# Macaron block: fp4 feed-forwards around a gated complex scan layer

A Trainium2 kernel in raw Bass, and a series of changes to it. Each change is traced through the code, then its result is given.

The kernel runs a feed-forward half, an attention-like scan layer and a second feed-forward half over 16 token tiles, held as 8 pairs and 4 chunks of 512 tokens. Each engine has its own program in one block: sync moves data, the tensor engine transposes and multiplies into eight PSUM banks, the scalar engine evaluates activations, and GpSimd and the vector engine share the elementwise work. `ffn(first)` is a software pipeline over pairs with two slots per buffer, and the scan layer runs per pair and then per chunk. PSUM banks are reused by several phases, so bank 7 serves both `DOWN` and `A_OUT[2]`, and bank 5 serves `HT`, `A_QK`, `A_OUT[0]` and `A_OUT[3]`. Nearly all order between engines, and between dependent instructions of one engine, comes from counting semaphores.

## The inputs

The reference program's inputs, by name, type and shape:

~~~text
L0_attn_x: float32 [8, 256, 128]
L0_attn_gamma: float32 [128]
L0_attn_wq: float32 [128, 128]
L0_attn_wk: float32 [128, 128]
L0_attn_wv: float32 [128, 128]
L0_attn_wa: float32 [128, 256]
L0_attn_wg: float32 [128, 128]
L0_attn_wo: float32 [128, 128]
L0_ffn_w_gate: float32 [352, 128]
L0_ffn_w_up: float32 [352, 128]
L0_ffn_w_down: float32 [128, 352]
~~~

## The kernel

This version passes the check below. Parts that the changes do not touch are left out, as marked.

~~~python
from contextlib import ExitStack
import concourse.bass as bass
import numpy as np
from concourse import mybir
ALU = mybir.AluOpType
ACT = mybir.ActivationFunctionType
AX = mybir.AxisListType
F32 = mybir.dt.float32
BF16 = mybir.dt.bfloat16
P = 128
BANK = 512
BLOCK = 16
EPS = 1e-5
SIXTH = float(np.float32(1.0 / 6.0))
SCALE_MIN = 1e-12
TIE_DOWN = 1.0 + 2.0 ** -22
SQUARE_SCALE = float(2.0 ** 11 / np.sqrt(6.0))
MAGIC = float(2 ** 15 * round(4.0 / 3.0 * 2 ** 22 / 2 ** 15))
TO_INTEGER = float(1.5 * 2 ** 23)
TINY = 1e-18
def wait(eng, sem, value):
    if isinstance(value, int) and value <= 0:
        return
    eng.wait_ge(sem, value)
def macaron(nc, x, gamma, wq, wk, wv, wa, wg, wo, w_gate, w_up, w_down, out):
    B, N, D = x.shape
    I = w_gate.shape[0]
    assert D == P and N == 2 * P
    TILES = B * N // P
    PAIRS = TILES // 2
    XB = 2 * D // BLOCK
    HB = 2 * I // BLOCK
    PD = 2 * D
    PI = 2 * I
    CH = [(c, min(P, I - c)) for c in range(0, I, P)]
    NCH = len(CH)
    GU_COLS = 2 * NCH * D
    W_COLS = GU_COLS + I
    REST = CH[-1][1]
    LOADS = 4
    TL = TILES // LOADS
    CHUNK = BANK
    CHUNKS = B * N // CHUNK
    SEQS = CHUNK // N
    CHUNK_TILES = CHUNK // P
    x_v = x.rearrange("b (s p) d -> p (b s) d", p=P)
    out_v = out.rearrange("b (s p) d -> p (b s) d", p=P)
    with ExitStack() as ctx:
        def sb(name, shape, dt=F32):
            return ctx.enter_context(nc.sbuf_tensor(name, shape, dt))
        def sem(name):
            return ctx.enter_context(nc.semaphore(name))
        psum = ctx.enter_context(nc.psum_tensor("psum", [P, 8, BANK], F32))
# ... lines 54 to 101 left out
        L = B * N
# ... lines 103 to 121 left out
        GATE, UP, XT, HT, DOWN = 0, 2, 4, 5, 7
        A_RI, A_QK, A_VG = (0, 3), (1, 5), (2, 6)
        A_XT = 4
        A_OUT = (5, 6, 7, 5)
# ... lines 126 to 225 left out
        attn_added = sem("attn_added")
        def wait_apart(eng, sem, value):
            eng.wait_ge(consts, 1)
            eng.wait_ge(sem, value)
        def there(k):
            return not isinstance(k, int) or 0 <= k < PAIRS
        def steps(eng, first, step):
            for k in range(2):
                step(first + k, k, k)
            with eng.Fori((first + 2) // 2, (first + PAIRS - 2) // 2) as j:
                for s in range(2):
                    step(2 * j + s, 2 * j + (s - first), s)
            for k in range(PAIRS - 2, PAIRS + 2):
                step(first + k, k, k % 2)
        def blocks(ap, n):
            return ap.rearrange("p (b k) -> p b k", k=BLOCK)
        def spread(ap, n):
            return ap.unsqueeze(2).to_broadcast([P, n, BLOCK])
        def deferred(i):
            return isinstance(i, int) and i >= PAIRS - 2
        block = ctx.enter_context(nc.Block())
        @block.sync
        def _(sp):
            for n in range(LOADS):
                sp.dma_start(x_tok[:, n * TL:(n + 1) * TL, :], x_v[:, n * TL:(n + 1) * TL, :]).then_inc(x_in[n], 16)
                if n == 0:
                    sp.dma_start(w_raw[:, NCH * D:(2 * NCH - 1) * D].rearrange("p (c k) -> p c k", k=D),
                                 w_up[0:(NCH - 1) * P, :].rearrange("(c p) k -> p c k", p=P)).then_inc(w_in, 16)
                    sp.dma_start(w_raw[0:REST, (2 * NCH - 1) * D:2 * NCH * D], w_up[(NCH - 1) * P:I, :]).then_inc(w_in, 16)
            sp.dma_start(gamma_col[:, :], gamma.rearrange("(p o) -> p o", o=1)).then_inc(gamma_in, 16)
            for n, w in enumerate((wq, wk, wv, wg)):
                sp.dma_start(proj_raw[:, 2 + n, :], w).then_inc(proj_in, 16)
            sp.dma_start(proj_raw[:, 0:2, :], wa.rearrange("k (c n) -> k c n", c=2)).then_inc(proj_in, 16)
            sp.dma_start(wo_sb[:, :], wo).then_inc(proj_in, 16)
            with sp.Fori(0, PAIRS) as i:
                sp.wait_ge(ffn_added, PAIRS + 3 + i)
                sp.dma_start(out_v[:, bass.ds(2 * i, 2), :], x_tok[:, bass.ds(2 * i, 2), :]).then_inc(out_done, 16)
            sp.wait_ge(out_done, 16 * PAIRS)
        @block.tensor
        def _(pe):
# ... lines 266 to 280 left out
            def turn_h(i, slot):
                pe.wait_ge(h_fp4ed, i + 1)
                pe.wait_ge(h_T_ready, i + 1)
                for t in range(2):
                    for c, (at, n) in enumerate(CH):
                        mm = nc.tensor.transpose(psum[0:n, HT + t, c * P:(c + 1) * P],
                                                 h_fp4[:, slot, t * I + at:t * I + at + n], ident[:, :])
                mm.then_inc(h_turned, 1)
            def down_mm(i, slot):
                pe.wait_ge(h_T_ready, i + 2)
# ... lines 291 to 297 left out
            def ffn(first):
                def step(i, k, slot):
                    if there(k + 1):
                        turn_x(i + 1, 1 - slot)
                    if there(k - 2):
                        turn_h(i - 2, slot)
                    if there(k + 1):
                        gate_up_mm(i + 1, 1 - slot, 0)
                    if there(k - 2):
                        down_mm(i - 2, slot)
                    if there(k + 1):
                        gate_up_mm(i + 1, 1 - slot, 1)
                    if first > 0 and isinstance(k, int) and k == 1:
                        pe.wait_ge(attn_added, CHUNKS)
                    if first == 0 and isinstance(k, int) and k == PAIRS - 2:
                        turn_a(0, 0)
                    if first == 0 and isinstance(k, int) and k == PAIRS - 1:
                        pe.wait_ge(proj_ready, 1)
                        project(0, 0)
                    if first == 0 and isinstance(k, int) and k == PAIRS:
                        turn_a(1, 1)
                turn_x(first, 0)
                if first == 0:
                    pe.wait_ge(w_ready, 2)
                else:
                    pe.wait_ge(kv_ready, PAIRS)
                    pe.wait_ge(q_gate_ready, PAIRS)
                for t in range(2):
                    gate_up_mm(first, 0, t)
                if first == 0:
                    turn_down_weights()
                    pe.wait_ge(w_ready, 4)
                    pe.wait_ge(ht_pad, 1)
                else:
                    project_out(2)
                    project_out(3)
                steps(pe, first, step)
            def turn_down_weights():
                pe.wait_ge(w_fp4ed, 2)
                for c, (at, n) in enumerate(CH):
                    mm = nc.tensor.transpose(psum[0:n, DOWN, c * P:(c + 1) * P],
                                             w_raw[:, GU_COLS + at:GU_COLS + at + n], ident[:, :])
                mm.then_inc(w_turned, 1)
            def turn_a(i, slot):
                pe.wait_ge(a_normed, 2 * i + 2)
                wait(pe, a_T_ready, i)
                for t in range(2):
                    at = (2 * i + t) * D
                    mm = nc.tensor.transpose(psum[:, A_XT, t * P:(t + 1) * P], a_norm[:, at:at + D], ident[:, :])
                mm.then_inc(a_turned, 1)
            def project(i, slot):
# ... lines 349 to 352 left out
                wait(pe, y_half_ready, i - 1)
                wait(pe, gate_ready, i - 1)
                wait(pe, kv_ready, i - 1)
                for bank, half, w in ((A_RI, 0, 0), (A_RI, 1, 1), (A_QK, 0, 2), (A_QK, 1, 3), (A_VG, 0, 4), (A_VG, 1, 5)):
                    mm = nc.tensor.matmul(psum[:, bank[slot], half * N:(half + 1) * N], proj_w[:, w, :],
                                          a_T[:, slot, :], start=True, stop=True)
                mm.then_inc(projected, 1)
            def project_out(c):
                pe.wait_ge(y_ready, c + 1)
                wait(pe, attn_added, c - 2)
                for t in range(CHUNK_TILES):
                    at = c * CHUNK + t * P
                    mm = nc.tensor.matmul(psum[:, A_OUT[c], t * D:(t + 1) * D], y_out[:, at:at + P], wo_sb[:, :],
                                          start=True, stop=True)
                mm.then_inc(attn_out, 1)
# ... lines 368 to 376 left out
            for i in range(1, PAIRS):
                project(i, i % 2)
                if i == 1:
                    turn_a(2, 0)
                if i + 2 < PAIRS:
                    turn_a(i + 2, i % 2)
            pe.wait_ge(kv_ready, PAIRS)
            pe.wait_ge(gate_ready, PAIRS)
            project_out(0)
            project_out(1)
            ffn(PAIRS)
        @block.scalar
        def _(act):
            def square_weights(n, a, b):
                act.wait_ge(w_valued, n)
                nc.scalar.activation(w_sq[:, a:b], w_raw[:, a:b], ACT.Square, scale=SQUARE_SCALE).then_inc(w_squared, 1)
            def turned_weights():
                act.wait_ge(w_turned, 1)
                nc.scalar.copy(gate_T[:, :], psum[:, GATE, 0:I]).then_inc(w_ready, 1)
                act.wait_ge(w_turned, 2)
                nc.scalar.copy(up_T[:, :], psum[:, GATE + 1, 0:I]).then_inc(w_ready, 1)
            def down_weights():
                act.wait_ge(w_turned, 3)
                nc.scalar.copy(down_T[:, 0:NCH - 1, :], psum[:, DOWN, 0:(NCH - 1) * P].rearrange("p (c n) -> p c n", n=D)
                               ).then_inc(w_ready, 1)
                nc.scalar.copy(down_T[0:REST, NCH - 1, :], psum[0:REST, DOWN, (NCH - 1) * P:NCH * P]).then_inc(w_ready, 1)
            def copy_a(i, slot):
                act.wait_ge(a_turned, i + 1)
                wait(act, projected, i - 1)
                nc.scalar.copy(a_T[:, slot, :], psum[:, A_XT, 0:PD]).then_inc(a_T_ready, 1)
            def silu_of_gate(slot):
                nc.scalar.activation(gate[:, slot, :], psum[:, A_VG[slot], N:2 * N], ACT.Silu).then_inc(gate_ready, 1)
            def take(i, slot):
                act.wait_ge(projected, i + 1)
                wait(act, kv_ready, i - 1)
                wait(act, q_gate_ready, i - 1)
                wait(act, radius2_ready, i - 1)
                nc.scalar.copy(qk[:, slot, :, :].rearrange("p h n -> p (h n)"), psum[:, A_QK[slot], :]).then_inc(qk_copied, 1)
                nc.scalar.activation(a_sq[:, slot, :, :].rearrange("p h n -> p (h n)"), psum[:, A_RI[slot], :],
                                     ACT.Square).then_inc(a_squared, 1)
                if not deferred(i):
                    silu_of_gate(slot)
            def norm_x(i, k, slot, first):
                if slot == 0:
                    wait_apart(act, norm_ready, k + 2 if first == 0 else k + 2 + 2 * (CHUNKS + PAIRS))
                for t in range(2):
                    at = bass.ds(2 * k + t, 1)
                    nc.scalar.activation(x_norm[:, slot, t * D:(t + 1) * D], x_tok[:, at, :].rearrange("p a b -> p (a b)"),
                                         ACT.Identity, scale=norm_scale[:, at], bias=norm_shift[:, at]
                                         ).then_inc(x_normed, 1)
            def square_x(i, slot):
                act.wait_ge(x_valued, i + 1)
                nc.scalar.activation(x_sq[:, slot, :], x_val[:, slot, :], ACT.Square,
                                     scale=SQUARE_SCALE).then_inc(x_squared, 1)
            def copy_x(i, slot):
                act.wait_ge(x_turned, i + 1)
                wait(act, gate_up, 2 * i - 2)
                nc.scalar.copy(x_T[:, slot, :], xT_ps).then_inc(x_T_ready, 1)
            def silu_gate(i, slot):
                act.wait_ge(gate_up, 2 * i + 2)
                nc.scalar.activation(silu[:, slot, :, :], gate_ps, ACT.Silu).then_inc(silu_ready, 1)
            def square_h(i, slot):
                act.wait_ge(h_valued, i + 1)
                nc.scalar.activation(h_sq[:, slot, :], h_val[:, slot, :], ACT.Square,
                                     scale=SQUARE_SCALE).then_inc(h_squared, 1)
            def copy_h(i, slot):
                act.wait_ge(h_turned, i + 3)
                act.wait_ge(down_ready, i + 1)
                nc.scalar.copy(h_T[:, slot, :, :, :].rearrange("p t c k -> p t (c k)"), hT_ps).then_inc(h_T_ready, 1)
            def ffn(first):
                def step(i, k, slot):
                    if there(k + 2):
                        norm_x(i + 2, k + 2, slot, first)
                    if there(k + 1):
                        copy_x(i + 1, 1 - slot)
                    if there(k - 1):
                        square_h(i - 1, 1 - slot)
                    if there(k - 2):
                        copy_h(i - 2, slot)
                    if there(k + 2):
                        square_x(i + 2, slot)
                    if there(k + 1):
                        silu_gate(i + 1, 1 - slot)
                    if first == 0 and isinstance(k, int) and k == PAIRS - 2:
                        copy_a(0, 0)
                    if first == 0 and isinstance(k, int) and k == PAIRS:
                        take(0, 0)
                        copy_a(1, 1)
                norm_x(first, 0, 0, first)
                norm_x(first + 1, 1, 1, first)
                if first == 0:
                    square_weights(1, 0, GU_COLS)
                square_x(first, 0)
                square_x(first + 1, 1)
                if first == 0:
                    turned_weights()
                copy_x(first, 0)
                if first == 0:
                    square_weights(2, GU_COLS, W_COLS)
                silu_gate(first, 0)
                if first == 0:
                    down_weights()
                steps(act, first, step)
# ... lines 480 to 487 left out
            copy_a(3, 1)
            take(1, 1)
            with act.Fori(1, PAIRS // 2 - 1) as j:
                i = 2 * j
                for s in range(2):
                    take(i + s, s)
                    copy_a(i + s + 2, s)
            def root(c):
                act.wait_ge(radius2_ready, 2 * c + 2)
                r = radius[:, c * CHUNK:(c + 1) * CHUNK]
                nc.scalar.activation(r, r, ACT.Sqrt).then_inc(radius_ready, 1)
            root(0)
            root(1)
            take(PAIRS - 2, 0)
            root(2)
            take(PAIRS - 1, 1)
            root(3)
            act.wait_ge(consts, 4)
            for c in range(CHUNKS):
                at = bass.ds(c * CHUNK, CHUNK)
                act.wait_ge(denom_ready, c + 1)
                nc.scalar.activation(recip[:, at], denom[:, at], ACT.Ln, bias=tiny[:, 0:1]).then_inc(log_ready, 1)
            for c in range(CHUNKS):
                at = bass.ds(c * CHUNK, CHUNK)
                act.wait_ge(log_ready, c + 1)
                nc.scalar.activation(recip[:, at], recip[:, at], ACT.Exp, scale=-1.0).then_inc(recip_ready, 1)
            for c in range(CHUNKS):
                at = bass.ds(c * CHUNK, CHUNK)
                act.wait_ge(tangent_ready, c + 1)
                nc.scalar.activation(turns[:, at], tangent[:, at], ACT.Arctan, scale=-2.0).then_inc(atan_ready, 1)
                act.wait_ge(denom_ready, c + 1)
                nc.scalar.activation(radius[:, at], radius[:, at], ACT.Tanh, scale=0.5).then_inc(tanh_ready, 1)
            act.wait_ge(kv_ready, PAIRS)
            act.wait_ge(q_gate_ready, PAIRS - 2)
            silu_of_gate(0)
            silu_of_gate(1)
            for c in range(CHUNKS):
                at = bass.ds(c * CHUNK, CHUNK)
                act.wait_ge(frac_ready, c + 1)
                nc.scalar.activation(cosine[:, at], turns[:, at], ACT.Abs).then_inc(abs_ready, 1)
                nc.scalar.activation(sine[:, at], turns[:, at], ACT.Sin, scale=float(2 * np.pi)).then_inc(sin_ready, 1)
                act.wait_ge(abs_ready, c + 1)
                nc.scalar.activation(cosine[:, at], cosine[:, at], ACT.Sin, scale=float(-2 * np.pi),
                                     bias=half_pi[:, 0:1]).then_inc(cos_ready, 1)
            ffn(PAIRS)
        @block.gpsimd
        def _(pool):
            def layer_norm_scale(c, first):
                n = CHUNK_TILES
                at = slice(c * n, (c + 1) * n)
                count = c + 1 if first == 0 else CHUNKS + PAIRS + c + 1
                turned = c + 1 if first == 0 else CHUNKS + c + 1
                pool.wait_ge(varied, turned * n)
                nc.gpsimd.tensor_scalar(norm_sq[:, at], mean_var[:, at, 1], EPS, None, ALU.add).then_inc(norm_squared, 1)
                nc.gpsimd.tensor_scalar(norm_shift[:, at], mean_var[:, at, 0], -1.0, None, ALU.mult).then_inc(mean_turned, 1)
                pool.wait_ge(norm_squared, count)
                nc.gpsimd.tensor_tensor(norm_scale[:, at], norm_sq[:, at], minus_half[:, 0:n], ALU.pow).then_inc(norm_ready, 1)
                pool.wait_ge(mean_turned, turned)
                pool.wait_ge(norm_ready, 2 * count - 1)
                nc.gpsimd.tensor_tensor(norm_shift[:, at], norm_shift[:, at], norm_scale[:, at], ALU.mult
                                        ).then_inc(norm_ready, 1)
            def value_x(i, slot):
                pool.wait_ge(x_inverse, i + 1)
                nc.gpsimd.tensor_tensor(blocks(x_val[:, slot, :], XB), blocks(x_norm[:, slot, :], XB),
                                        spread(x_inv[:, slot, :], XB), ALU.mult).then_inc(x_valued, 1)
            def fp4_x(i, slot):
                pool.wait_ge(x_rounded, i + 1)
                wait(pool, x_turned, i - 1)
                nc.gpsimd.tensor_tensor(blocks(x_fp4[:, slot, :], XB), blocks(x_round[:, slot, :], XB),
                                        spread(x_nscale[:, slot, :], XB), ALU.mult).then_inc(x_fp4ed, 1)
            def value_h(i, slot):
                pool.wait_ge(h_inverse, i + 1)
                nc.gpsimd.tensor_tensor(blocks(h_val[:, slot, :], HB), blocks(hid[:, slot, :], HB),
                                        spread(h_inv[:, slot, :], HB), ALU.mult).then_inc(h_valued, 1)
            def fp4_h(i, slot):
                pool.wait_ge(h_rounded, i + 1)
                pool.wait_ge(h_turned, i + 1)
                nc.gpsimd.tensor_tensor(blocks(h_fp4[:, slot, :], HB), blocks(h_round[:, slot, :], HB),
                                        spread(h_nscale[:, slot, :], HB), ALU.mult).then_inc(h_fp4ed, 1)
            def attn_norm_scale(i, slot, varied):
                at = bass.ds(2 * i, 2)
                wait_apart(pool, pair_varied[0], varied)
                wait_apart(pool, pair_varied[1], varied)
                nc.gpsimd.tensor_scalar(pair_sq[:, slot, :], pair_mean_var[:, slot, :, 1], D + EPS, EPS * EPS,
                                        ALU.mult, ALU.add).then_inc(norm_squared, 1)
                nc.gpsimd.tensor_copy(mean[:, at], pair_mean_var[:, slot, :, 0]).then_inc(norm_ready, 1)
                pool.wait_ge(norm_squared, i + (CHUNKS + 1))
                nc.gpsimd.tensor_tensor(norm_scale[:, at], pair_sq[:, slot, :], minus_half[:, 0:2], ALU.pow
                                        ).then_inc(norm_ready, 1)
            def ffn(first):
                def step(i, k, slot):
                    if there(k + 2):
                        value_x(i + 2, slot)
                    if there(k):
                        value_h(i, slot)
                    if there(k + 2):
                        fp4_x(i + 2, slot)
                    if there(k - 1):
                        fp4_h(i - 1, 1 - slot)
                    if there(k - 2) and first == 0:
                        attn_norm_scale(i - 2, slot, i + 1)
                    if first > 0 and isinstance(k, int) and k < 2:
                        layer_norm_scale(2 + k, PAIRS)
                for s in range(2):
                    value_x(first + s, s)
                if first > 0:
                    layer_norm_scale(1, PAIRS)
                for s in range(2):
                    fp4_x(first + s, s)
                if first == 0:
                    for c in range(1, CHUNKS):
                        layer_norm_scale(c, 0)
                    pool.wait_ge(gamma_in, 16)
                    nc.gpsimd.tensor_scalar(gamma_s[:, :], gamma_col[:, :], float(np.float32(np.sqrt(D))), None, ALU.mult
                                            ).then_inc(gamma_ready, 1)
                steps(pool, first, step)
            nc.gpsimd.memset(warm[:, :], 0.0).then_inc(warm_zero, 1)
            nc.gpsimd.memset(ident[:, :], 0.0).then_inc(ident_zero, 1)
            nc.gpsimd.memset(minus_half[:, :], -0.5).then_inc(consts, 1)
            nc.gpsimd.memset(half_pi[:, :], float(np.pi / 2)).then_inc(consts, 1)
            nc.gpsimd.memset(tiny[:, :], TINY).then_inc(consts, 1)
            nc.gpsimd.memset(zeros[:, :], 0.0).then_inc(consts, 1)
            pool.wait_ge(ident_zero, 1)
            nc.gpsimd.affine_select(out=ident[:, :], in_=ident[:, :], compare_op=ALU.not_equal, fill=1.0,
                                    base=0, pattern=[[-1, P]], channel_multiplier=1).then_inc(ident_ready, 1)
            pool.wait_ge(consts, 1)
            layer_norm_scale(0, 0)
            ffn(0)
            def square_sum(i, slot):
                at = bass.ds(i * N, N)
                pool.wait_ge(a_squared, i + 1)
                nc.gpsimd.tensor_tensor(radius[:, at], a_sq[:, slot, 0, :], a_sq[:, slot, 1, :], ALU.add
                                        ).then_inc(radius2_ready, 1)
            def gate_q(i, slot):
                at = bass.ds(i * N, N)
                pool.wait_ge(qk_copied, i + 1)
                pool.wait_ge(gate_ready, i + 1)
                nc.gpsimd.tensor_tensor(q_gate[:, at], qk[:, slot, 0, :], gate[:, slot, :], ALU.mult
                                        ).then_inc(q_gate_ready, 1)
            with pool.Fori(0, PAIRS // 2 - 1) as j:
                i = 2 * j
                for s in range(2):
                    square_sum(i + s, s)
                    gate_q(i + s, s)
            square_sum(PAIRS - 2, 0)
            square_sum(PAIRS - 1, 1)
            for c in range(CHUNKS):
                at = bass.ds(c * CHUNK, CHUNK)
                pool.wait_ge(recip_ready, c + 1)
                pool.wait_ge(y_half_ready, 2 * c + 2)
                nc.gpsimd.tensor_tensor(y_half[:, at], y_half[:, at], recip[:, at], ALU.mult).then_inc(t0_ready, 1)
            for c in range(CHUNKS):
                at = bass.ds(c * CHUNK, CHUNK)
                pool.wait_ge(atan_ready, c + 1)
                nc.gpsimd.tensor_scalar(turns[:, at], turns[:, at], float(1.0 / np.pi), 0.0, ALU.mult, ALU.add
                                        ).then_inc(turn_ready, 1)
            gate_q(PAIRS - 2, 0)
            gate_q(PAIRS - 1, 1)
            def turn_kv(c):
                at = bass.ds(c * CHUNK, CHUNK)
                pool.wait_ge(sin_ready, c + 1)
                nc.gpsimd.tensor_tensor(y_half[:, at], kv[:, at], sine[:, at], ALU.mult).then_inc(kv_turned, 1)
                pool.wait_ge(cos_ready, c + 1)
                nc.gpsimd.tensor_tensor(denom[:, at], kv[:, at], cosine[:, at], ALU.mult).then_inc(kv_turned, 1)
            def sine_back(c):
                at = bass.ds(c * CHUNK, CHUNK)
                pool.wait_ge(scanned, 2 * c + 1)
                nc.gpsimd.tensor_tensor(y_half[:, at], sine[:, at], tangent[:, at], ALU.mult).then_inc(sin_back, 1)
            turn_kv(0)
            for c in range(CHUNKS):
                if c + 1 < CHUNKS:
                    turn_kv(c + 1)
                if c == 2:
                    layer_norm_scale(0, PAIRS)
                sine_back(c)
            ffn(PAIRS)
        @block.vector
        def _(dve):
            dve.sem_inc(h_T_ready, 1)
            dve.sem_inc(pair_stated[0], 2)
            dve.sem_inc(pair_stated[1], 2)
            dve.sem_inc(pair_varied[0], 2)
# ... lines 670 to 672 left out
            dve.sem_inc(h_turned, 2)
            nc.vector.memset(psum[REST:P, HT:HT + 2, (NCH - 1) * P:NCH * P], 0.0).then_inc(ht_pad, 1)
            nc.vector.memset(w_raw[REST:P, (NCH - 1) * D:NCH * D], 0.0).then_inc(w_pad, 1)
            nc.vector.memset(w_raw[REST:P, (2 * NCH - 1) * D:2 * NCH * D], 0.0).then_inc(w_pad, 1)
# ... lines 677 to 687 left out
            def block_amax(amax, src, n):
                return nc.vector.tensor_reduce(amax, blocks(src, n), AX.X, ALU.max, apply_absolute_value=True)
# ... lines 690 to 693 left out
            def round_add(out, sq, val):
                return nc.vector.scalar_tensor_tensor(out=out, in0=sq, scalar=MAGIC, in1=val, op0=ALU.add, op1=ALU.add)
            def round_subtract(out, sq):
                return nc.vector.scalar_tensor_tensor(out=out, in0=sq, scalar=MAGIC, in1=out, op0=ALU.add, op1=ALU.subtract)
            def amax_x(i, slot):
                dve.wait_ge(x_normed, 2 * i + 2)
                block_amax(x_amax[:, slot, :], x_norm[:, slot, :], XB).then_inc(x_amaxed, 1)
# ... lines 701 to 704 left out
            def invert_x(i, slot):
                dve.wait_ge(x_scaled, 2 * i + 2)
                nc.vector.reciprocal(x_inv[:, slot, :], x_inv[:, slot, :]).then_inc(x_inverse, 1)
            def add_x(i, slot):
                dve.wait_ge(x_squared, i + 1)
                round_add(x_round[:, slot, :], x_sq[:, slot, :], x_val[:, slot, :]).then_inc(x_added, 1)
            def subtract_x(i, slot):
                dve.wait_ge(x_added, i + 1)
                round_subtract(x_round[:, slot, :], x_sq[:, slot, :]).then_inc(x_rounded, 1)
# ... lines 714 to 717 left out
            def amax_h(i, slot):
                dve.wait_ge(hid_ready, i + 1)
                block_amax(h_amax[:, slot, :], hid[:, slot, :], HB).then_inc(h_amaxed, 1)
            def scale_h(i, slot):
                dve.wait_ge(h_amaxed, i + 1)
                wait(dve, h_fp4ed, i - 1)
                block_scale(h_amax[:, slot, :], h_nscale[:, slot, :], h_inv[:, slot, :], h_scaled)
            def invert_h(i, slot):
                dve.wait_ge(h_scaled, 2 * i + 2)
                nc.vector.reciprocal(h_inv[:, slot, :], h_inv[:, slot, :]).then_inc(h_inverse, 1)
            def add_h(i, slot):
                dve.wait_ge(h_squared, i + 1)
                round_add(h_round[:, slot, :], h_sq[:, slot, :], h_val[:, slot, :]).then_inc(h_added, 1)
            def subtract_h(i, slot):
                dve.wait_ge(h_added, i + 1)
                round_subtract(h_round[:, slot, :], h_sq[:, slot, :]).then_inc(h_rounded, 1)
            def ffn(first):
                def leave(i, k):
                    at = x_tok[:, bass.ds(2 * k, 2), :]
                    dve.wait_ge(down_ready, i + 3)
                    nc.vector.scalar_tensor_tensor(out=at, in0=down_ps.rearrange("p (t d) -> p t d", t=2),
                                                   scalar=0.5, in1=at, op0=ALU.mult, op1=ALU.add).then_inc(ffn_added, 1)
                def attn_stats(k, slot):
                    wait_apart(dve, ffn_added, k + 3)
                    for t in range(2):
                        nc.vector.bn_stats(stats[:, t, :], x_tok[:, bass.ds(2 * k + t, 1), :].rearrange("p a b -> p (a b)")
                                           ).then_inc(pair_stated[t], 1)
                    for t in range(2):
                        wait_apart(dve, pair_stated[t], k + 3)
                        nc.vector.bn_aggr(pair_mean_var[:, slot, t, :], stats[:, t, :]).then_inc(pair_varied[t], 1)
                def step(i, k, slot):
                    if there(k):
                        hidden(i, slot)
                    if there(k + 2):
                        amax_x(i + 2, slot)
                    if there(k):
                        amax_h(i, slot)
                    if there(k + 2):
                        scale_x(i + 2, slot)
                    if there(k):
                        scale_h(i, slot)
                    if there(k + 2):
                        invert_x(i + 2, slot)
                    if there(k):
                        invert_h(i, slot)
                    if first > 0 and isinstance(k, int) and k == 0:
                        add_attn(2)
                    if there(k - 1):
                        add_h(i - 1, 1 - slot)
                    if there(k + 2):
                        add_x(i + 2, slot)
                        subtract_x(i + 2, slot)
                    if there(k - 1):
                        subtract_h(i - 1, 1 - slot)
                    if first == 0 and isinstance(k, int) and k == PAIRS:
                        for n in range(1, PAIRS - 2):
                            norm_a(n)
                    if there(k - 2):
                        leave(i - 2, k - 2)
                    if there(k - 2) and first == 0:
                        attn_stats(k - 2, slot)
                    if first > 0 and isinstance(k, int) and k == 1:
                        add_attn(3)
                    if first == 0 and isinstance(k, int) and k == PAIRS - 2:
                        norm_a(0)
                    if first == 0 and isinstance(k, int) and k == PAIRS:
                        from_psum(0, 0)
                steps(dve, first, step)
            def weights(n, a, b):
                ba, bb = a // BLOCK, b // BLOCK
                w, amax, nscale, inv = w_raw[:, a:b], w_amax[:, ba:bb], w_nscale[:, ba:bb], w_inv[:, ba:bb]
                def w_amax_scale():
                    block_amax(amax, w, bb - ba).then_inc(w_amaxed, 1)
                    dve.wait_ge(w_amaxed, n)
                    block_scale(amax, nscale, inv, w_scaled)
                    dve.wait_ge(w_scaled, 2 * n)
                    nc.vector.reciprocal(inv, inv).then_inc(w_inverse, 1)
                def w_value():
                    dve.wait_ge(w_inverse, n)
                    nc.vector.tensor_tensor(blocks(w, bb - ba), blocks(w, bb - ba), spread(inv, bb - ba), ALU.mult
                                            ).then_inc(w_valued, 1)
                def w_add():
                    dve.wait_ge(w_squared, n)
                    round_add(w_round[:, a:b], w_sq[:, a:b], w).then_inc(w_added, 1)
                def w_subtract():
                    dve.wait_ge(w_added, n)
                    round_subtract(w_round[:, a:b], w_sq[:, a:b]).then_inc(w_rounded, 1)
                def w_fp4():
                    dve.wait_ge(w_rounded, n)
                    nc.vector.tensor_tensor(blocks(w, bb - ba), blocks(w_round[:, a:b], bb - ba), spread(nscale, bb - ba),
                                            ALU.mult).then_inc(w_fp4ed, 1)
                return w_amax_scale, w_value, w_add, w_subtract, w_fp4
            def x_values(i):
                for stage in (amax_x, scale_x, invert_x):
                    for s in range(2):
                        stage(i + s, s)
            def x_rounding(i):
                for stage in (add_x, subtract_x):
                    for s in range(2):
                        stage(i + s, s)
            def norm_a(i):
                dve.wait_ge(norm_ready, 2 * (CHUNKS + i + 1))
                for t in range(2):
                    at = (2 * i + t) * D
                    normed(a_norm[:, at:at + D], 2 * i + t).then_inc(a_normed, 1)
            def from_psum(i, slot):
                at = bass.ds(i * N, N)
                dve.wait_ge(a_squared, i + 1)
                nc.vector.tensor_scalar(side[:, at], psum[:, A_RI[slot], 0:N], 0.0, 0.5, ALU.is_ge, ALU.subtract
                                        ).then_inc(side_ready, 1)
                dve.wait_ge(side_ready, i + 1)
                nc.vector.tensor_tensor(real_abs[:, at], side[:, at], psum[:, A_RI[slot], 0:N], ALU.mult
                                        ).then_inc(real_ready, 1)
                nc.vector.tensor_tensor(y_half[:, at], side[:, at], psum[:, A_RI[slot], N:2 * N], ALU.mult
                                        ).then_inc(y_half_ready, 1)
                if deferred(i):
                    dve.wait_ge(qk_copied, i + 1)
                else:
                    dve.wait_ge(gate_ready, i + 1)
                nc.vector.tensor_tensor(kv[:, at], qk[:, slot, 1, :], psum[:, A_VG[slot], 0:N], ALU.mult
                                        ).then_inc(kv_ready, 1)
            w_amax_scale, w_value, w_add, w_subtract, w_fp4 = weights(1, 0, GU_COLS)
            dve.wait_ge(x_in[0], 16)
            chunk_stats(0, 1)
            dve.wait_ge(w_in, 16 * 4)
# ... lines 843 to 864 left out
            nc.vector.tensor_scalar(proj_w[:, :, :], proj_raw[:, :, :], gamma_s[:, 0:1], None, ALU.mult
                                    ).then_inc(proj_ready, 1)
            ffn(0)
            for i in range(PAIRS - 2, PAIRS):
                norm_a(i)
            from_psum(1, 1)
            with dve.Fori(1, PAIRS // 2 - 1) as j:
                for s in range(2):
                    from_psum(2 * j + s, s)
            def denominator(c):
                at = bass.ds(c * CHUNK, CHUNK)
                dve.wait_ge(real_ready, 2 * c + 2)
                dve.wait_ge(radius_ready, c + 1)
                nc.vector.scalar_tensor_tensor(out=denom[:, at], in0=real_abs[:, at], scalar=2.0, in1=radius[:, at],
                                               op0=ALU.mult, op1=ALU.add).then_inc(denom_ready, 1)
            from_psum(PAIRS - 2, 0)
            denominator(0)
            denominator(1)
            from_psum(PAIRS - 1, 1)
            denominator(2)
            denominator(3)
            for c in range(CHUNKS):
                at = bass.ds(c * CHUNK, CHUNK)
                dve.wait_ge(recip_ready, c + 1)
                nc.vector.tensor_tensor(denom[:, at], denom[:, at], recip[:, at], ALU.mult).then_inc(product_ready, 1)
                dve.wait_ge(product_ready, c + 1)
                dve.wait_ge(t0_ready, c + 1)
# ... lines 892 to 894 left out
            for c in range(CHUNKS):
# ... lines 896 to 908 left out
                nc.vector.memset(coef[:, at].rearrange("p (b n) -> p b n", n=N)[:, :, 0:1], 0.0).then_inc(coef_cut, 1)
            def scans(c):
                at = bass.ds(c * CHUNK, CHUNK)
                dve.wait_ge(coef_cut, c + 1)
                dve.wait_ge(kv_turned, 2 * c + 1)
                nc.vector.tensor_tensor_scan(tangent[:, at], coef[:, at], y_half[:, at], 0.0, ALU.mult, ALU.add
                                             ).then_inc(scanned, 1)
                dve.wait_ge(kv_turned, 2 * c + 2)
                nc.vector.tensor_tensor_scan(recip[:, at], coef[:, at], denom[:, at], 0.0, ALU.mult, ALU.add
                                             ).then_inc(scanned, 1)
            def recombine(c):
                at = bass.ds(c * CHUNK, CHUNK)
                dve.wait_ge(scanned, 2 * c + 2)
                nc.vector.tensor_tensor(denom[:, at], cosine[:, at], recip[:, at], ALU.mult).then_inc(cos_back, 1)
                dve.wait_ge(cos_back, c + 1)
                dve.wait_ge(sin_back, c + 1)
                nc.vector.tensor_tensor(denom[:, at], denom[:, at], y_half[:, at], ALU.add).then_inc(y_sum, 1)
                dve.wait_ge(y_sum, c + 1)
                nc.vector.tensor_tensor(y_out[:, at], denom[:, at], q_gate[:, at], ALU.mult).then_inc(y_ready, 1)
            def add_attn(c):
                at = bass.ds(c * CHUNK_TILES, CHUNK_TILES)
                dve.wait_ge(attn_out, c + 1)
                nc.vector.tensor_tensor(x_tok[:, at, :].rearrange("p t d -> p (t d)"),
                                        psum[:, A_OUT[c], :],
                                        x_tok[:, at, :].rearrange("p t d -> p (t d)"), ALU.add).then_inc(attn_added, 1)
                dve.wait_ge(attn_added, c + 1)
                chunk_stats(c, CHUNKS + c + 1)
            dve.wait_ge(q_gate_ready, PAIRS)
            scans(0)
            scans(1)
            recombine(0)
            scans(2)
            add_attn(0)
            recombine(1)
            scans(3)
            x_values(PAIRS)
            add_attn(1)
            x_rounding(PAIRS)
            recombine(2)
            recombine(3)
            ffn(PAIRS)
_INS = ["L0_attn_x", "L0_attn_gamma", "L0_attn_wq", "L0_attn_wk", "L0_attn_wv", "L0_attn_wa", "L0_attn_wg", "L0_attn_wo",
        "L0_ffn_w_gate", "L0_ffn_w_up", "L0_ffn_w_down"]
_OUTS = [((8, 256, 128), "float32")]
def kernel(**inputs):
    import numpy as _np
    import concourse.bacc as _bacc
    from concourse import mybir as _mybir
# ... lines 957 to 959 left out
    for name in _INS:
        a = _np.ascontiguousarray(inputs[name])
        arrays[f"in_{name}_dram"] = a
        args.append(nc.dram_tensor(f"in_{name}_dram", a.shape, _mybir.dt.from_np(a.dtype), kind="ExternalInput").ap())
    for i, (shape, dtype) in enumerate(_OUTS):
        dt = _mybir.dt.from_np(_np.dtype(dtype))
        args.append(nc.dram_tensor(f"out_{i}_dram", shape, dt, kind="ExternalOutput").ap())
# ... lines 967 to 970 left out
~~~

## The check

Each version is built for the chip and then run in the instruction-level simulator with its race detector on. The run must end, and the outputs must be finite and agree with the reference within bounds. A version can fail by a data race (a PSUM bank conflict among them), a semaphore race, a deadlock, NaN or inf, wrong values, a read of memory that it has not written, or a refusal by the build. The simulator fills memory that was never written with NaN and refuses most reads of bytes that still belong to an earlier tile.

## Change 1, to the kernel above

~~~diff
--- before.py
+++ after.py
@@ -238,11 +238,9 @@
             for k in range(PAIRS - 2, PAIRS + 2):
                 step(first + k, k, k % 2)
         def blocks(ap, n):
-            return ap.rearrange("p (b k) -> p b k", k=BLOCK)
+            return ap.rearrange("p (b k) -> p b k", b=n, k=BLOCK)
         def spread(ap, n):
             return ap.unsqueeze(2).to_broadcast([P, n, BLOCK])
-        def deferred(i):
-            return isinstance(i, int) and i >= PAIRS - 2
         block = ctx.enter_context(nc.Block())
         @block.sync
         def _(sp):
@@ -404,8 +402,6 @@
                 act.wait_ge(a_turned, i + 1)
                 wait(act, projected, i - 1)
                 nc.scalar.copy(a_T[:, slot, :], psum[:, A_XT, 0:PD]).then_inc(a_T_ready, 1)
-            def silu_of_gate(slot):
-                nc.scalar.activation(gate[:, slot, :], psum[:, A_VG[slot], N:2 * N], ACT.Silu).then_inc(gate_ready, 1)
             def take(i, slot):
                 act.wait_ge(projected, i + 1)
                 wait(act, kv_ready, i - 1)
@@ -414,8 +410,7 @@
                 nc.scalar.copy(qk[:, slot, :, :].rearrange("p h n -> p (h n)"), psum[:, A_QK[slot], :]).then_inc(qk_copied, 1)
                 nc.scalar.activation(a_sq[:, slot, :, :].rearrange("p h n -> p (h n)"), psum[:, A_RI[slot], :],
                                      ACT.Square).then_inc(a_squared, 1)
-                if not deferred(i):
-                    silu_of_gate(slot)
+                nc.scalar.activation(gate[:, slot, :], psum[:, A_VG[slot], N:2 * N], ACT.Silu).then_inc(gate_ready, 1)
             def norm_x(i, k, slot, first):
                 if slot == 0:
                     wait_apart(act, norm_ready, k + 2 if first == 0 else k + 2 + 2 * (CHUNKS + PAIRS))
@@ -492,16 +487,12 @@
                 for s in range(2):
                     take(i + s, s)
                     copy_a(i + s + 2, s)
-            def root(c):
+            for s in range(2):
+                take(PAIRS - 2 + s, s)
+            for c in range(CHUNKS):
                 act.wait_ge(radius2_ready, 2 * c + 2)
-                r = radius[:, c * CHUNK:(c + 1) * CHUNK]
+                r = radius[:, bass.ds(c * CHUNK, CHUNK)]
                 nc.scalar.activation(r, r, ACT.Sqrt).then_inc(radius_ready, 1)
-            root(0)
-            root(1)
-            take(PAIRS - 2, 0)
-            root(2)
-            take(PAIRS - 1, 1)
-            root(3)
             act.wait_ge(consts, 4)
             for c in range(CHUNKS):
                 at = bass.ds(c * CHUNK, CHUNK)
@@ -517,10 +508,7 @@
                 nc.scalar.activation(turns[:, at], tangent[:, at], ACT.Arctan, scale=-2.0).then_inc(atan_ready, 1)
                 act.wait_ge(denom_ready, c + 1)
                 nc.scalar.activation(radius[:, at], radius[:, at], ACT.Tanh, scale=0.5).then_inc(tanh_ready, 1)
-            act.wait_ge(kv_ready, PAIRS)
-            act.wait_ge(q_gate_ready, PAIRS - 2)
-            silu_of_gate(0)
-            silu_of_gate(1)
+            nc.scalar.activation(warm[:, :], half_pi[:, :], ACT.Silu)
             for c in range(CHUNKS):
                 at = bass.ds(c * CHUNK, CHUNK)
                 act.wait_ge(frac_ready, c + 1)
@@ -613,24 +601,19 @@
             pool.wait_ge(consts, 1)
             layer_norm_scale(0, 0)
             ffn(0)
-            def square_sum(i, slot):
+            def attn_products(i, slot):
                 at = bass.ds(i * N, N)
                 pool.wait_ge(a_squared, i + 1)
                 nc.gpsimd.tensor_tensor(radius[:, at], a_sq[:, slot, 0, :], a_sq[:, slot, 1, :], ALU.add
                                         ).then_inc(radius2_ready, 1)
-            def gate_q(i, slot):
-                at = bass.ds(i * N, N)
                 pool.wait_ge(qk_copied, i + 1)
                 pool.wait_ge(gate_ready, i + 1)
                 nc.gpsimd.tensor_tensor(q_gate[:, at], qk[:, slot, 0, :], gate[:, slot, :], ALU.mult
                                         ).then_inc(q_gate_ready, 1)
-            with pool.Fori(0, PAIRS // 2 - 1) as j:
+            with pool.Fori(0, PAIRS // 2) as j:
                 i = 2 * j
                 for s in range(2):
-                    square_sum(i + s, s)
-                    gate_q(i + s, s)
-            square_sum(PAIRS - 2, 0)
-            square_sum(PAIRS - 1, 1)
+                    attn_products(i + s, s)
             for c in range(CHUNKS):
                 at = bass.ds(c * CHUNK, CHUNK)
                 pool.wait_ge(recip_ready, c + 1)
@@ -641,8 +624,6 @@
                 pool.wait_ge(atan_ready, c + 1)
                 nc.gpsimd.tensor_scalar(turns[:, at], turns[:, at], float(1.0 / np.pi), 0.0, ALU.mult, ALU.add
                                         ).then_inc(turn_ready, 1)
-            gate_q(PAIRS - 2, 0)
-            gate_q(PAIRS - 1, 1)
             def turn_kv(c):
                 at = bass.ds(c * CHUNK, CHUNK)
                 pool.wait_ge(sin_ready, c + 1)
@@ -830,10 +811,7 @@
                                         ).then_inc(real_ready, 1)
                 nc.vector.tensor_tensor(y_half[:, at], side[:, at], psum[:, A_RI[slot], N:2 * N], ALU.mult
                                         ).then_inc(y_half_ready, 1)
-                if deferred(i):
-                    dve.wait_ge(qk_copied, i + 1)
-                else:
-                    dve.wait_ge(gate_ready, i + 1)
+                dve.wait_ge(gate_ready, i + 1)
                 nc.vector.tensor_tensor(kv[:, at], qk[:, slot, 1, :], psum[:, A_VG[slot], 0:N], ALU.mult
                                         ).then_inc(kv_ready, 1)
             w_amax_scale, w_value, w_add, w_subtract, w_fp4 = weights(1, 0, GU_COLS)
@@ -868,21 +846,15 @@
             for i in range(PAIRS - 2, PAIRS):
                 norm_a(i)
             from_psum(1, 1)
-            with dve.Fori(1, PAIRS // 2 - 1) as j:
+            with dve.Fori(1, PAIRS // 2) as j:
                 for s in range(2):
                     from_psum(2 * j + s, s)
-            def denominator(c):
-                at = bass.ds(c * CHUNK, CHUNK)
-                dve.wait_ge(real_ready, 2 * c + 2)
+            dve.wait_ge(real_ready, PAIRS)
+            for c in range(CHUNKS):
+                at = bass.ds(c * CHUNK, CHUNK)
                 dve.wait_ge(radius_ready, c + 1)
                 nc.vector.scalar_tensor_tensor(out=denom[:, at], in0=real_abs[:, at], scalar=2.0, in1=radius[:, at],
                                                op0=ALU.mult, op1=ALU.add).then_inc(denom_ready, 1)
-            from_psum(PAIRS - 2, 0)
-            denominator(0)
-            denominator(1)
-            from_psum(PAIRS - 1, 1)
-            denominator(2)
-            denominator(3)
             for c in range(CHUNKS):
                 at = bass.ds(c * CHUNK, CHUNK)
                 dve.wait_ge(recip_ready, c + 1)
~~~

The change runs the last two pairs' gate Silu inside `take`, merges `square_sum` and `gate_q` into `attn_products`, moves the roots and denominators after all pairs, and adds a Silu into `warm`. Two things are to be checked: whether the waits on `gate_ready`, `q_gate_ready` and `kv_ready` form no cycle for the last two pairs, and whether the Silu from `half_pi` into `warm` is ordered after earlier accesses.

`take(i)` waits for `projected` at `i + 1` and for `kv_ready`, `q_gate_ready` and `radius2_ready` at `i - 1`; its Silu raises `gate_ready`. For pair 7 the last three are wanted at 6. `from_psum` and `attn_products` of pair 5 supply them, `kv_ready` and `q_gate_ready` after `gate_ready` at 6 from `take` of pair 5. `project(7, 1)` also asks for 6. Every wait names a lower pair or an earlier step of the same pair, and the wait of `from_psum` for `gate_ready` keeps its `kv` product behind the Silu on bank `A_VG[slot]`. The roots follow both takes and want `radius2_ready` up to 8, which Pool's `Fori(0, PAIRS // 2)` gives in eight calls. The denominators want `real_ready` at 8, raised by eight `from_psum` calls. No circle exists.

The new Silu reads `half_pi` and writes `warm`. Before it stands `act.wait_ge(consts, 4)`. The four `consts` memsets, `half_pi` among them, follow the `warm` memset on Pool, where each core finishes its share of one instruction before the next. ACT has also waited for its own `log_ready` at 4, and its queue is strict FIFO, so whatever compute it issued before those Ln instructions is finished. Later `Sin` instructions only read `half_pi`.

Verdict: it passes the check.

Result: the version passed the check.

## Change 2, on top of change 1

~~~diff
--- before.py
+++ after.py
@@ -41,7 +41,6 @@
     TL = TILES // LOADS
     CHUNK = BANK
     CHUNKS = B * N // CHUNK
-    SEQS = CHUNK // N
     CHUNK_TILES = CHUNK // P
     x_v = x.rearrange("b (s p) d -> p (b s) d", p=P)
     out_v = out.rearrange("b (s p) d -> p (b s) d", p=P)
@@ -380,8 +379,8 @@
                     turn_a(i + 2, i % 2)
             pe.wait_ge(kv_ready, PAIRS)
             pe.wait_ge(gate_ready, PAIRS)
-            project_out(0)
-            project_out(1)
+            for c in range(CHUNKS - 1):
+                project_out(c)
             ffn(PAIRS)
         @block.scalar
         def _(act):
~~~

The change removes the constant `SEQS` and has the tensor engine call `project_out` for every chunk but the last before `ffn(PAIRS)`, whose own calls stay. Two things are to be checked: whether an `attn_out` count of `c + 1` still means that `psum[:, A_OUT[c], :]` holds chunk `c`, and whether no matmul writes bank `A_OUT[2]` while `add_attn(2)` may read it.

The tensor engine calls `project_out` with 0, 1 and 2 before `ffn(PAIRS)`, and `ffn` still calls `project_out(2)` and `project_out(3)`. `attn_out` therefore rises five times: to 1, 2 and 3 for chunks 0, 1 and 2, to 4 for chunk 2 again, to 5 for chunk 3. Counts 1 to 3 name their chunk. Count 4 does not, so the wait in `add_attn(3)` no longer vouches for chunk 3.

`A_OUT[2]` is bank 7. In step 0 `add_attn(2)` waits for `attn_out` at 3, which the first `project_out(2)` supplies, and reads all 512 columns. The repeated call waits for `y_ready` at 3, already reached; `wait(pe, attn_added, c - 2)` gets 0 and emits nothing. `pe.wait_ge(attn_added, CHUNKS)` stands only in step 1.

The repeated matmuls thus write bank 7 unordered against the vector read. The Trainium skill's page "PSUM — Partial Sum Buffer" forbids two engines on one bank and quadrant at once, so equal values do not excuse it. `add_attn(3)` comes later, in step 1.

Verdict: it fails with a data race.

Result: the version failed with a data race.

~~~text
PsumBankConflict: PSUM bank conflict (core 0): DVE READ(psum) and the earlier PE WRITE(psum) both use PSUM bank 7, partitions 0-31, and nothing orders them: the earlier instruction is PE instruction #239 and engine DVE is only synchronized with PE instructions through #235. Two engines may not access one 2048-byte PSUM bank within the same 32-partition quadrant at the same time, reads included and whether or not their bytes overlap (here partitions 0-127 on PE and 0-127 on DVE): the bank is one single-ported RAM per partition and the hardware does not arbitrate. On trn2 the NEFF runs to completion and NRT reports TRAINIUM_NC_ERROR_TYPE_PSUM_COLLISION (NRT_EXEC_COMPLETED_WITH_ERR, code 1004), a colliding read can return corrupted data and a colliding Activation or DVE write is mostly dropped; measured for every pairing of a PE write, an Activation read or write and a DVE read or write in one block, clean across quadrants and across banks. Order the two with a semaphore wait, or put them on different banks. (neuron-cc's scheduler fences such pairs, in a pass concourse does not run; Tile serializes the accesses to each PSUM bank.)
[cut]
~~~

## Change 3, on top of change 1

~~~diff
--- before.py
+++ after.py
@@ -41,7 +41,6 @@
     TL = TILES // LOADS
     CHUNK = BANK
     CHUNKS = B * N // CHUNK
-    SEQS = CHUNK // N
     CHUNK_TILES = CHUNK // P
     x_v = x.rearrange("b (s p) d -> p (b s) d", p=P)
     out_v = out.rearrange("b (s p) d -> p (b s) d", p=P)
@@ -238,7 +237,7 @@
             for k in range(PAIRS - 2, PAIRS + 2):
                 step(first + k, k, k % 2)
         def blocks(ap, n):
-            return ap.rearrange("p (b k) -> p b k", b=n, k=BLOCK)
+            return ap.rearrange("p (b k) -> p b k", k=BLOCK)
         def spread(ap, n):
             return ap.unsqueeze(2).to_broadcast([P, n, BLOCK])
         block = ctx.enter_context(nc.Block())
@@ -327,8 +326,7 @@
                     pe.wait_ge(w_ready, 4)
                     pe.wait_ge(ht_pad, 1)
                 else:
-                    project_out(2)
-                    project_out(3)
+                    project_out(CHUNKS - 1)
                 steps(pe, first, step)
             def turn_down_weights():
                 pe.wait_ge(w_fp4ed, 2)
~~~

The change removes `SEQS`, drops the explicit block count from `blocks`, and leaves `project_out(CHUNKS - 1)` as the only output projection inside `ffn`. Two things are to be checked: whether `psum[:, A_OUT[2], :]` holds chunk 2's projection when `add_attn(2)` reads it, and whether `attn_out` and `attn_added` reach every count that `add_attn(3)` and the tensor engine wait for.

`A_OUT` is `(5, 6, 7, 5)`. The calls that remain are `project_out(0)`, `project_out(1)` and `project_out(CHUNKS - 1)`, which is chunk 3, so their matmuls write banks 5, 6 and 5. In step 0 `add_attn(2)` waits for `attn_out` at 3, and that third increment now comes from chunk 3. It then reads 512 columns on 128 partitions of bank 7.

Bank 7 otherwise serves as `DOWN`. `turn_down_weights` writes rows `0:n` only, and its last block has `n` equal to `REST`, below 128, as the memset of `psum[REST:P, HT:HT + 2, (NCH - 1) * P:NCH * P]` shows. `leave` takes `down_ps` as two blocks of 128 columns. The whole bank was filled by the four matmuls of `project_out(2)`, which are gone, so the read takes cells never written, and leftovers of the feed-forward elsewhere.

`attn_out` ends at 3. `add_attn(3)` wants 4, `attn_added` stops at 3, and the tensor engine's wait for `CHUNKS` = 4 starves. That second fault lies in step 1, behind the read in step 0.

Verdict: it reads memory that it has not written, or goes out of bounds.

Result: the version read memory that it had not written, or went out of bounds.

~~~text
RuntimeError: Attempt to read data for psum tensor psum (id: 1) accessed memory that's partially uninitialized
~~~

## Change 4, on top of change 1

~~~diff
--- before.py
+++ after.py
@@ -238,7 +238,7 @@
             for k in range(PAIRS - 2, PAIRS + 2):
                 step(first + k, k, k % 2)
         def blocks(ap, n):
-            return ap.rearrange("p (b k) -> p b k", b=n, k=BLOCK)
+            return ap.rearrange("p (b k) -> p b k", k=BLOCK)
         def spread(ap, n):
             return ap.unsqueeze(2).to_broadcast([P, n, BLOCK])
         block = ctx.enter_context(nc.Block())
@@ -380,8 +380,8 @@
                     turn_a(i + 2, i % 2)
             pe.wait_ge(kv_ready, PAIRS)
             pe.wait_ge(gate_ready, PAIRS)
-            project_out(0)
-            project_out(1)
+            for c in range(CHUNKS - 1):
+                project_out(c)
             ffn(PAIRS)
         @block.scalar
         def _(act):
@@ -574,15 +574,15 @@
                         fp4_h(i - 1, 1 - slot)
                     if there(k - 2) and first == 0:
                         attn_norm_scale(i - 2, slot, i + 1)
-                    if first > 0 and isinstance(k, int) and k < 2:
-                        layer_norm_scale(2 + k, PAIRS)
+                    if first > 0 and isinstance(k, int) and k == 0:
+                        layer_norm_scale(CHUNKS - 1, PAIRS)
                 for s in range(2):
                     value_x(first + s, s)
-                if first > 0:
-                    layer_norm_scale(1, PAIRS)
                 for s in range(2):
                     fp4_x(first + s, s)
-                if first == 0:
+                if first > 0:
+                    layer_norm_scale(CHUNKS - 2, PAIRS)
+                else:
                     for c in range(1, CHUNKS):
                         layer_norm_scale(c, 0)
                     pool.wait_ge(gamma_in, 16)
@@ -638,9 +638,9 @@
             for c in range(CHUNKS):
                 if c + 1 < CHUNKS:
                     turn_kv(c + 1)
-                if c == 2:
-                    layer_norm_scale(0, PAIRS)
                 sine_back(c)
+                if c > 1:
+                    layer_norm_scale(c - 2, PAIRS)
             ffn(PAIRS)
         @block.vector
         def _(dve):
@@ -741,8 +741,6 @@
                         invert_x(i + 2, slot)
                     if there(k):
                         invert_h(i, slot)
-                    if first > 0 and isinstance(k, int) and k == 0:
-                        add_attn(2)
                     if there(k - 1):
                         add_h(i - 1, 1 - slot)
                     if there(k + 2):
@@ -757,8 +755,8 @@
                         leave(i - 2, k - 2)
                     if there(k - 2) and first == 0:
                         attn_stats(k - 2, slot)
-                    if first > 0 and isinstance(k, int) and k == 1:
-                        add_attn(3)
+                    if first > 0 and isinstance(k, int) and k == 0:
+                        add_attn(CHUNKS - 1)
                     if first == 0 and isinstance(k, int) and k == PAIRS - 2:
                         norm_a(0)
                     if first == 0 and isinstance(k, int) and k == PAIRS:
@@ -908,16 +906,17 @@
             dve.wait_ge(q_gate_ready, PAIRS)
             scans(0)
             scans(1)
-            recombine(0)
-            scans(2)
-            add_attn(0)
-            recombine(1)
-            scans(3)
-            x_values(PAIRS)
-            add_attn(1)
-            x_rounding(PAIRS)
-            recombine(2)
-            recombine(3)
+            for c in range(CHUNKS):
+                recombine(c)
+                if c + 2 < CHUNKS:
+                    scans(c + 2)
+                if c < 2:
+                    add_attn(c)
+                if c == 1:
+                    x_values(PAIRS)
+                if c == 2:
+                    x_rounding(PAIRS)
+            add_attn(CHUNKS - 2)
             ffn(PAIRS)
 _INS = ["L0_attn_x", "L0_attn_gamma", "L0_attn_wq", "L0_attn_wk", "L0_attn_wv", "L0_attn_wa", "L0_attn_wg", "L0_attn_wo",
         "L0_ffn_w_gate", "L0_ffn_w_up", "L0_ffn_w_down"]
~~~

The change projects all chunks but the last before `ffn(PAIRS)`, keeps the projections inside `ffn`, and moves `add_attn` and `layer_norm_scale` for later chunks earlier. Two things are to be checked: whether the regrouped vector and GpSimd sequences can meet each other's waits on `varied`, `sin_back` and `x_inverse`, and whether each chunk is projected once, so that `attn_out` at `c + 1` vouches for bank `A_OUT[c]`.

Pool runs `layer_norm_scale(0, PAIRS)` after `sine_back(2)` and wants `varied` at 20. `add_attn(0)` supplies it, right after `scans(2)`, needing `attn_out` at 1. `layer_norm_scale(1, PAIRS)` wants 24 from `add_attn(1)`, behind `recombine(1)`, which needs `sin_back` at 2. `x_values(PAIRS)` raises `x_inverse` to 10 before `x_rounding(PAIRS)`, and `value_x` asks for 9 and 10. `recombine(3)` wants `sin_back` at 4, raised before Pool's `ffn(PAIRS)`. No circle closes here.

The tensor engine projects chunks 0, 1 and 2, and then `ffn` calls `project_out(2)` again and `project_out(3)`. The first projection of chunk 2 brings `attn_out` to 3, and `add_attn(CHUNKS - 2)` reads bank 7. The second `project_out(2)` writes bank 7 after `y_ready` at 3, which `recombine(2)` raised before that read; `wait(pe, attn_added, c - 2)` gets 0 and returns. So the tensor engine overwrites the bank with nothing ordering it after the vector read.

The repeat also raises `attn_out` to 4, so `add_attn(3)` is not held for chunk 3. That stands inside `ffn`, after the bank 7 read.

Verdict: it fails with a data race.

Result: the version failed with a data race.

~~~text
PsumBankConflict: PSUM bank conflict (core 0): PE WRITE(psum) and the earlier DVE READ(psum) both use PSUM bank 7, partitions 0-31, and nothing orders them: the earlier instruction is DVE instruction #327 and engine PE is only synchronized with DVE instructions through #322. Two engines may not access one 2048-byte PSUM bank within the same 32-partition quadrant at the same time, reads included and whether or not their bytes overlap (here partitions 0-127 on DVE and 0-127 on PE): the bank is one single-ported RAM per partition and the hardware does not arbitrate. On trn2 the NEFF runs to completion and NRT reports TRAINIUM_NC_ERROR_TYPE_PSUM_COLLISION (NRT_EXEC_COMPLETED_WITH_ERR, code 1004), a colliding read can return corrupted data and a colliding Activation or DVE write is mostly dropped; measured for every pairing of a PE write, an Activation read or write and a DVE read or write in one block, clean across quadrants and across banks. Order the two with a semaphore wait, or put them on different banks. (neuron-cc's scheduler fences such pairs, in a pass concourse does not run; Tile serializes the accesses to each PSUM bank.)
[cut]
~~~

## Change 5, on top of change 1

~~~diff
--- before.py
+++ after.py
@@ -238,7 +238,7 @@
             for k in range(PAIRS - 2, PAIRS + 2):
                 step(first + k, k, k % 2)
         def blocks(ap, n):
-            return ap.rearrange("p (b k) -> p b k", b=n, k=BLOCK)
+            return ap.rearrange("p (b k) -> p b k", k=BLOCK)
         def spread(ap, n):
             return ap.unsqueeze(2).to_broadcast([P, n, BLOCK])
         block = ctx.enter_context(nc.Block())
@@ -327,8 +327,7 @@
                     pe.wait_ge(w_ready, 4)
                     pe.wait_ge(ht_pad, 1)
                 else:
-                    project_out(2)
-                    project_out(3)
+                    project_out(CHUNKS - 1)
                 steps(pe, first, step)
             def turn_down_weights():
                 pe.wait_ge(w_fp4ed, 2)
@@ -380,8 +379,8 @@
                     turn_a(i + 2, i % 2)
             pe.wait_ge(kv_ready, PAIRS)
             pe.wait_ge(gate_ready, PAIRS)
-            project_out(0)
-            project_out(1)
+            for c in range(CHUNKS - 1):
+                project_out(c)
             ffn(PAIRS)
         @block.scalar
         def _(act):
@@ -574,15 +573,15 @@
                         fp4_h(i - 1, 1 - slot)
                     if there(k - 2) and first == 0:
                         attn_norm_scale(i - 2, slot, i + 1)
-                    if first > 0 and isinstance(k, int) and k < 2:
-                        layer_norm_scale(2 + k, PAIRS)
+                    if first > 0 and isinstance(k, int) and k == 0:
+                        layer_norm_scale(CHUNKS - 1, PAIRS)
                 for s in range(2):
                     value_x(first + s, s)
-                if first > 0:
-                    layer_norm_scale(1, PAIRS)
                 for s in range(2):
                     fp4_x(first + s, s)
-                if first == 0:
+                if first > 0:
+                    layer_norm_scale(CHUNKS - 2, PAIRS)
+                else:
                     for c in range(1, CHUNKS):
                         layer_norm_scale(c, 0)
                     pool.wait_ge(gamma_in, 16)
@@ -638,9 +637,9 @@
             for c in range(CHUNKS):
                 if c + 1 < CHUNKS:
                     turn_kv(c + 1)
-                if c == 2:
-                    layer_norm_scale(0, PAIRS)
                 sine_back(c)
+                if c > 1:
+                    layer_norm_scale(c - 2, PAIRS)
             ffn(PAIRS)
         @block.vector
         def _(dve):
@@ -741,8 +740,6 @@
                         invert_x(i + 2, slot)
                     if there(k):
                         invert_h(i, slot)
-                    if first > 0 and isinstance(k, int) and k == 0:
-                        add_attn(2)
                     if there(k - 1):
                         add_h(i - 1, 1 - slot)
                     if there(k + 2):
@@ -757,8 +754,8 @@
                         leave(i - 2, k - 2)
                     if there(k - 2) and first == 0:
                         attn_stats(k - 2, slot)
-                    if first > 0 and isinstance(k, int) and k == 1:
-                        add_attn(3)
+                    if first > 0 and isinstance(k, int) and k == 0:
+                        add_attn(CHUNKS - 1)
                     if first == 0 and isinstance(k, int) and k == PAIRS - 2:
                         norm_a(0)
                     if first == 0 and isinstance(k, int) and k == PAIRS:
@@ -908,16 +905,17 @@
             dve.wait_ge(q_gate_ready, PAIRS)
             scans(0)
             scans(1)
-            recombine(0)
-            scans(2)
-            add_attn(0)
-            recombine(1)
-            scans(3)
-            x_values(PAIRS)
-            add_attn(1)
-            x_rounding(PAIRS)
-            recombine(2)
-            recombine(3)
+            for c in range(CHUNKS):
+                recombine(c)
+                if c + 2 < CHUNKS:
+                    scans(c + 2)
+                if c < 2:
+                    add_attn(c)
+                if c == 1:
+                    x_values(PAIRS)
+                if c == 2:
+                    x_rounding(PAIRS)
+            add_attn(CHUNKS - 2)
             ffn(PAIRS)
 _INS = ["L0_attn_x", "L0_attn_gamma", "L0_attn_wq", "L0_attn_wk", "L0_attn_wv", "L0_attn_wa", "L0_attn_wg", "L0_attn_wo",
         "L0_ffn_w_gate", "L0_ffn_w_up", "L0_ffn_w_down"]
~~~

The change projects and adds all chunks but the last around the scan loop and normalises chunks 0 and 1 there, leaving one `project_out` and one `add_attn`, for the last chunk, and `layer_norm_scale` for the last two chunks in `ffn(PAIRS)`. Two things are to be checked: whether the reordered waits on `varied`, `norm_ready`, `x_squared` and `y_ready` form no cycle across engines, and whether bank `A_OUT[3]` is written only after `add_attn(0)` has read it and is drained before `turn_h`.

The vector loop issues `scans(2)`, then `add_attn(0)`; `scans(3)`, `add_attn(1)`, `x_values(PAIRS)`; then `recombine(2)`, `x_rounding(PAIRS)`, `recombine(3)`, and `add_attn(CHUNKS - 2)` after it. Pool wants `varied` at 20 and 24 for chunks 0 and 1, both from adds standing before `x_values`. `norm_x` wants `norm_ready` at 26, which is 24 plus chunk 0's two. `x_rounding` wants `x_squared` at 9 and 10, behind Pool's `value_x`, which needs `x_inverse` from `x_values`. `project_out(2)` wants `y_ready` at 3 from `recombine(2)`, and `add_attn(2)` then brings `varied` to 28. `project_out(3)` wants `y_ready` at 4 from `recombine(3)`. Step 0's `add_attn(CHUNKS - 1)` gives 32. Each wait points at earlier work, so no circle exists.

Each chunk is projected once, so `attn_out` at 4 means chunk 3. Its bank 5 is guarded by `wait(pe, attn_added, c - 2)` with value 1, raised by `add_attn(0)`. In step 1 the tensor engine waits for `attn_added` at 4, raised by the add of chunk 3. `turn_h` first runs at `k` = 2, so banks 5 and 6 are drained.

Verdict: it passes the check.

Result: the version passed the check.

## Change 6, on top of change 5

~~~diff
--- before.py
+++ after.py
@@ -41,7 +41,6 @@
     TL = TILES // LOADS
     CHUNK = BANK
     CHUNKS = B * N // CHUNK
-    SEQS = CHUNK // N
     CHUNK_TILES = CHUNK // P
     x_v = x.rearrange("b (s p) d -> p (b s) d", p=P)
     out_v = out.rearrange("b (s p) d -> p (b s) d", p=P)
@@ -238,7 +237,7 @@
             for k in range(PAIRS - 2, PAIRS + 2):
                 step(first + k, k, k % 2)
         def blocks(ap, n):
-            return ap.rearrange("p (b k) -> p b k", k=BLOCK)
+            return ap.rearrange("p (b k) -> p b k", b=n, k=BLOCK)
         def spread(ap, n):
             return ap.unsqueeze(2).to_broadcast([P, n, BLOCK])
         block = ctx.enter_context(nc.Block())
@@ -327,7 +326,8 @@
                     pe.wait_ge(w_ready, 4)
                     pe.wait_ge(ht_pad, 1)
                 else:
-                    project_out(CHUNKS - 1)
+                    project_out(2)
+                    project_out(3)
                 steps(pe, first, step)
             def turn_down_weights():
                 pe.wait_ge(w_fp4ed, 2)
@@ -379,8 +379,8 @@
                     turn_a(i + 2, i % 2)
             pe.wait_ge(kv_ready, PAIRS)
             pe.wait_ge(gate_ready, PAIRS)
-            for c in range(CHUNKS - 1):
-                project_out(c)
+            project_out(0)
+            project_out(1)
             ffn(PAIRS)
         @block.scalar
         def _(act):
@@ -573,15 +573,15 @@
                         fp4_h(i - 1, 1 - slot)
                     if there(k - 2) and first == 0:
                         attn_norm_scale(i - 2, slot, i + 1)
-                    if first > 0 and isinstance(k, int) and k == 0:
-                        layer_norm_scale(CHUNKS - 1, PAIRS)
+                    if first > 0 and isinstance(k, int) and k < 2:
+                        layer_norm_scale(2 + k, PAIRS)
                 for s in range(2):
                     value_x(first + s, s)
+                if first > 0:
+                    layer_norm_scale(1, PAIRS)
                 for s in range(2):
                     fp4_x(first + s, s)
-                if first > 0:
-                    layer_norm_scale(CHUNKS - 2, PAIRS)
-                else:
+                if first == 0:
                     for c in range(1, CHUNKS):
                         layer_norm_scale(c, 0)
                     pool.wait_ge(gamma_in, 16)
@@ -637,9 +637,9 @@
             for c in range(CHUNKS):
                 if c + 1 < CHUNKS:
                     turn_kv(c + 1)
+                if c == 2:
+                    layer_norm_scale(0, PAIRS)
                 sine_back(c)
-                if c > 1:
-                    layer_norm_scale(c - 2, PAIRS)
             ffn(PAIRS)
         @block.vector
         def _(dve):
@@ -740,6 +740,8 @@
                         invert_x(i + 2, slot)
                     if there(k):
                         invert_h(i, slot)
+                    if first > 0 and isinstance(k, int) and k == 0:
+                        add_attn(2)
                     if there(k - 1):
                         add_h(i - 1, 1 - slot)
                     if there(k + 2):
~~~

The change returns `project_out(2)` and the `layer_norm_scale` calls to their earlier places and puts `add_attn(2)` into step 0 of the vector engine's `ffn`, keeping its outer loop. Two things are to be checked: whether `add_attn(CHUNKS - 2)` before `ffn(PAIRS)` can have its `attn_out` wait met, and whether each chunk is added to `x_tok` once, so that `attn_added` and `varied` count distinct chunks.

`add_attn(CHUNKS - 2)` wants `attn_out` at 3, which comes from `project_out(2)` in the tensor engine's `ffn(PAIRS)`, behind the turn and gate products of pair 8. Their input `fp4_x(8)` needs `x_rounded` at 9, and `x_rounding(PAIRS)` runs at `c == 2`, ahead of that add. Pool's preceding `layer_norm_scale(1, PAIRS)` wants `varied` at 24 from `add_attn(1)`, also ahead. `y_ready` at 3 comes from `recombine(2)`. The wait is met.

That add brings `attn_added` to 3. Step 0 then calls `add_attn(2)` again: it writes chunk 2 of `x_tok` a second time, and `dve.wait_ge(attn_added, c + 1)` asks for 3, a count the first call already reached. `chunk_stats(2, 7)` so reads `x_tok` with nothing holding it behind the second write. The Trainium skill's page "VectorE: DVE Perf Modes" says the pipeline drain does not make such a same-engine read safe.

Chunk 2's projection is also added twice, which spoils the values, and `attn_added` reaches 4 before `add_attn(CHUNKS - 1)`. The unordered read follows the second add immediately and is met first.

Verdict: it fails with a data race.

Result: the version failed with a data race.

~~~text
RaceCondition: Single-core race (core 0)
READ(x_tok) without proper synchronization with prior op WRITE(x_tok) which is DVE instruction #345, but this READ is only synchronized with DVE instructions through #342.
Prior Instruction I-2177 : DVE TensorTensor wait:S[attn_out]>=3 out=[dt.float32@x_tok_set+1024:[[2048, 128], [1, 512]]] in=[dt.float32@psum_set+3584:[[4096, 128], [1, 512]], dt.float32@x_tok_set+1024:[[2048, 128], [1, 512]]] op=AluOpType.add  update:S[attn_added]++1
Current Instruction I-2180 : DVE BNStats wait:S[varied]>=24 out=[dt.float32@stats_set:[[24, 128], [1, 6]]] in=[dt.float32@x_tok_set+1024:[[2048, 128], [1, 128]]]  update:S[stated]++1
~~~
